# A change to a kernel

A Trainium2 kernel in Tile for eight cores. Each change is traced through the code before it is run; then its result is given, and at the end why.

## The inputs

From the reference program:

~~~python
kernel_name = 'mk_seq_postln_d1_jaxref_r8_450cb3'
_drawn_inputs = setup_float32
def setup_float32(seed: int=0):
    np.random.seed(seed)
    _w = jnp.asarray
    def _L0_attn_setup():
        import jax, jax.numpy as jnp
        import numpy as np
        import math
        EMBED_DIM = 128
        NUM_HEADS = 16
        HEAD_DIM = EMBED_DIM // NUM_HEADS
        key = jax.random.key(0)
        ks = jax.random.split(key, 5)
        B, S, D = (2, 256, EMBED_DIM)
        s = 1.0 / math.sqrt(D)
        x = jax.random.normal(ks[0], (B, S, D), dtype=jnp.float32)
        W_qkv = jax.random.normal(ks[1], (3 * D, D), dtype=jnp.float32) * s
        b_qkv = jax.random.normal(ks[2], (3 * D,), dtype=jnp.float32) * 0.01
        W_out = jax.random.normal(ks[3], (D, D), dtype=jnp.float32) * s
        b_out = jax.random.normal(ks[4], (D,), dtype=jnp.float32) * 0.01
        return {'x': x, 'W_qkv': W_qkv, 'b_qkv': b_qkv, 'W_out': W_out, 'b_out': b_out}
    _L0_attn_in = _L0_attn_setup()
    def _L0_ffn_setup():
        import jax, jax.numpy as jnp
        import numpy as np
        TOP_K = 8
        key = jax.random.key(0)
        ks = jax.random.split(key, 6)
        B, S, D, F, E = (2, 128, 128, 64, 64)
        x = jax.random.normal(ks[0], (B, S, D), dtype=jnp.float32)
        centroids = jax.random.normal(ks[1], (E, D), dtype=jnp.float32) * 0.05
        expert_biases = jnp.zeros((E,), dtype=jnp.float32)
        Ws_up = jax.random.normal(ks[2], (D, F), dtype=jnp.float32) / np.sqrt(D)
        Ws_down = jax.random.normal(ks[3], (F, D), dtype=jnp.float32) / np.sqrt(F)
        W_up = jax.random.normal(ks[4], (E, D, F), dtype=jnp.float32) / np.sqrt(D)
        W_down = jax.random.normal(ks[5], (E, F, D), dtype=jnp.float32) / np.sqrt(F)
        return {'x': x, 'centroids': centroids, 'expert_biases': expert_biases, 'Ws_up': Ws_up, 'Ws_down': Ws_down, 'W_up': W_up, 'W_down': W_down}
    _L0_ffn_in = _L0_ffn_setup()
    _d = {'L0_attn_x': _L0_attn_in['x'], 'L0_attn_W_qkv': _L0_attn_in['W_qkv'], 'L0_attn_b_qkv': _L0_attn_in['b_qkv'], 'L0_attn_W_out': _L0_attn_in['W_out'], 'L0_attn_b_out': _L0_attn_in['b_out'], 'L0_ffn_centroids': _L0_ffn_in['centroids'], 'L0_ffn_expert_biases': _L0_ffn_in['expert_biases'], 'L0_ffn_Ws_up': _L0_ffn_in['Ws_up'], 'L0_ffn_Ws_down': _L0_ffn_in['Ws_down'], 'L0_ffn_W_up': _L0_ffn_in['W_up'], 'L0_ffn_W_down': _L0_ffn_in['W_down']}
    _x0 = _d['L0_attn_x']
    _d['L0_attn_x'] = jax.random.normal(jax.random.fold_in(jax.random.key(0), 1), (4, 1024, 128), dtype=_x0.dtype)
    del _x0
    return _d
def setup_float32(seed=0):
    import zlib
    import numpy as np
    out = dict(_drawn_inputs(seed))
    spreads = {'L0_ffn_expert_biases': (0.0, 0.1)}
    factors = {}
    for name, (base, spread) in spreads.items():
        noise = np.random.default_rng([zlib.crc32(name.encode()), seed]).standard_normal(out[name].shape)
        drawn = base * np.exp(spread * noise) if base else spread * noise
        out[name] = jnp.asarray(drawn.astype(out[name].dtype))
    for name, factor in factors.items():
        out[name] = (out[name] * factor).astype(out[name].dtype)
    return out
def setup_inputs():
    return {k: jnp.asarray(v).astype(jnp.bfloat16) for k, v in setup_float32(0).items()}
~~~

## The kernel

This version passes the check below. Parts that the changes do not touch are left out, as marked.

~~~python
from collections import deque
from itertools import chain
import numpy as np
import ml_dtypes
import concourse.bass as bass
import concourse.tile as tile
from concourse import mybir
from concourse.masks import make_identity
BF = mybir.dt.bfloat16
F32 = mybir.dt.float32
ACTF = mybir.ActivationFunctionType
ALU = mybir.AluOpType
AX = mybir.AxisListType
ET = mybir.EngineType
S = 1024
H = 16
E = 64
NQ = 512
GROUPS = [(0, 256), (256, 128), (384, 128)]
NA = 384
MOE_ORDER = {ET.PE, ET.Activation, ET.DVE}
KD = 9
KF = 32
RT8 = float(np.sqrt(8.0))
SHIFT = 40.0
SMAX = 96.0
RDEN_HI = float(np.exp(8.0 + SHIFT))
DEN_HI = float(np.exp(80.0))
DIST = [(SMAX + 8.0 + 24.0) * 2.0 ** (0.5 * h) for h in range(H)]
NB = 6
TORD = (3, 2, 1, 0)
def input_shard_spec():
    return {"L0_attn_x": (("core_a", "core_b"), None, None)}
def _bf(a):
    return np.asarray(a, dtype=np.float32).astype(ml_dtypes.bfloat16)
def _tables():
# ... lines 37 to 62 left out
    pt = np.zeros((8, 128, 256), np.float32)
# ... lines 64 to 68 left out
    return ct, _bf(tabs), _bf(mask), _bf(pt)
def _segments(q0, q1, hp):
    segs = []
    dist = max(DIST[hp], DIST[hp + 1])
# ... lines 73 to 85 left out
    units, cur, used = [], [], 0
# ... lines 87 to 99 left out
def kernel(tc, ins, outs):
# ... lines 101 to 110 left out
    slope_d = nc.inline_tensor(
        np.concatenate([np.tile(slopes[None, :], (128, 1)), ((rows >= 0) & (rows < KD)).astype(np.float32)], axis=1), name="slope_tab"
# ... lines 113 to 116 left out
    cw_d = [nc.dram_tensor(f"cw_scratch{g}", [2, 32, n], BF) for g, (_, n) in enumerate(GROUPS[:-1])]
# ... lines 118 to 123 left out
    ):
        def st(shape, dt, name):
            return cst.tile(shape, dt, name=name)
        xs = st([128, 8, 128], BF, "xs")
        pt = st([128, 256], BF, "pt")
        wq = st([128, 3, 128], BF, "wq")
        idb = st([128, 128], BF, "idb")
# ... lines 131 to 135 left out
        wo = st([128, 128], BF, "wo")
        bvc = st([128, 1], BF, "bvc")
        boutb = st([128, 128], BF, "boutb")
        cen = st([64, 128], BF, "cen")
# ... lines 140 to 168 left out
        wpad = st([128, 2, 4, 128], BF, "wpad")
# ... lines 170 to 174 left out
        vaug = st([128, 8, H, 32], BF, "vaug")
# ... lines 176 to 193 left out
        idf = st([128, 128], F32, "idf")
        pf = st([128, 128], F32, "pf")
        cvec = st([128, 3, 4], F32, "cvec")
        xT = st([128, S], BF, "xT")
        qT = st([128, 2, 4, NQ], BF, "qT")
        kT = st([128, 4, S], BF, "kT")
        wvo = st([128, 2, 128], BF, "wvo")
# ... lines 201 to 206 left out
        cenT = st([128, 64], F32, "cenT")
        biasb = st([128, 128], F32, "biasb")
        cwb = [st([128, 32, n], BF, f"cwb{g}") for g, (_, n) in enumerate(GROUPS[:-1])]
        at = [st([128, n // 128, H, 8], BF, f"at{g}") for g, (_, n) in enumerate(GROUPS)]
        osb_all = st([128, 4, NQ], F32, "osb")
        osb = [osb_all[:, :, c0:c0 + n] for c0, n in GROUPS]
        def s_tile(name):
            return psS.tile([128, 2, 512], F32, name=name, tag="S")
        sus = []
        for g, (c0, n) in enumerate(GROUPS):
# ... lines 217 to 224 left out
        for i, (g, t, us, _, _) in enumerate(sus):
# ... lines 226 to 228 left out
        def scores(i):
            g, t, us, _, _ = sus[i]
            tiles = []
            work = [[], []]
            for hh in range(2):
                if us[hh] is None:
                    tiles.append(None)
                    continue
                sp = s_tile("sp")
                tiles.append(sp)
                for kb, a, b, kind, off in us[hh][0]:
                    for e in range(2):
                        work[hh].append((sp[:, e, off:off + b - a], 32 * (2 * hh + e), kb, a, b, kind))
            for j in range(0, max(len(w) for w in work), 2):
                for hh in range(2):
                    for o, r0, kb, a, b, kind in work[hh][j:j + 2]:
                        kk = KD if kind == "d" else KF
                        nc.tensor.matmul(
                            o, lhsT=kT[r0:r0 + kk, t, kb * 128:(kb + 1) * 128],
                            rhs=qT[r0:r0 + kk, 1 if kind == "m" else 0, t, a:b],
                            start=True, stop=True,
                        )
            return tiles
        def exps(i, tiles):
            g, t, us, _, _ = sus[i]
            ps = []
            for hh in range(2):
                if us[hh] is None:
                    ps.append(None)
                    continue
                unit, used = us[hh]
                p = wk.tile([128, 2, 512], BF, name="p", tag="p", bufs=8)
                nc.scalar.activation(p[:, :, 0:used], tiles[hh][:, :, 0:used], ACTF.Exp, scale=float(1.0 / RT8))
                ps.append(p)
            return ps
        def masks(i, ps):
            g, t, us, _, _ = sus[i]
            for hh in range(2):
                if us[hh] is None:
                    continue
                hp = 4 * t + 2 * hh
                p = ps[hh]
                for kb, a, b, kind, off in us[hh][0]:
                    if kind == "d":
                        m0 = a - 128 * kb
                        nc.vector.tensor_mul(
                            p[:, :, off:off + b - a], p[:, :, off:off + b - a], mask[:, hp:hp + 2, m0:m0 + b - a]
                        )
        def exact_attention():
            dist = wk.tile([128, 1920], F32, name="dist", tag="dist", bufs=1)
            nc.sync.dma_start(out=dist[:], in_=dist_d[:, :])
            slope = wk.tile([128, H + 4], F32, name="slope", tag="slope", bufs=1)
            nc.sync.dma_start(out=slope[:], in_=slope_d[:, :])
            osx = wk.tile([32, H, 128], F32, name="osx", tag="osx", bufs=1)
            with tc.For_i(0, 4) as jj:
                with tc.For_i(0, 4) as t, tc.For_i(0, 4) as gi:
                    qm = wk.tile([128, 128], BF, name="xqm", tag="xqm", bufs=1)
# ... lines 286 to 289 left out
                    vt = wk.tile([128, 8, 32], BF, name="xvt", tag="xvt", bufs=1)
# ... lines 291 to 297 left out
                    sb = wk.tile([128, 2, 512], F32, name="xsb", tag="xsb", bufs=1)
# ... lines 299 to 302 left out
                    mx = wk.tile([128, 1], F32, name="xmx", tag="xmx")
                    nc.vector.tensor_reduce(mx[:], sb[:].rearrange("p a n -> p (a n)"), axis=AX.X, op=ALU.max)
                    nc.vector.tensor_scalar(mx[:], mx[:], -1.0 / RT8, None, op0=ALU.mult)
                    p = wk.tile([128, 2, 512], BF, name="p", tag="p", bufs=8)
                    nc.scalar.activation(p[:], sb[:], ACTF.Exp, bias=mx[:], scale=1.0 / RT8)
                    tp = psS.tile([128, 8, 128], BF, name="xtp", tag="S")
# ... lines 309 to 311 left out
                    p2 = wk.tile([128, 8, 128], BF, name="p", tag="p", bufs=8)
                    nc.vector.tensor_copy(p2[:], tp[:])
                    o = psO.tile([32, 128], F32, name="xo", tag="O")
# ... lines 315 to 331 left out
        def norm_out(dn, j0, nt):
            stats = wk.tile([128, nt, 6], F32, name="stats2", tag="stats2")
            mv = wk.tile([128, nt, 2], F32, name="mv2", tag="mv2")
            for j in range(nt):
                nc.vector.bn_stats(stats[:, j, :], dn[:, j, :])
                nc.vector.bn_aggr(mv[:, j, :], stats[:, j, :])
            rstd = rstd_of(mv, nt)
            yield
            for j in range(nt):
                nc.vector.tensor_scalar(
                    res[:, j0 + j, :], dn[:, j, :], mv[:, j, 0:1], rstd[:, j:j + 1], op0=ALU.subtract, op1=ALU.mult
                )
# ... lines 344 to 347 left out
        def shared(g0, c0, n, shs=None):
            sh = s_tile("sh")[0:64, 0, 0:n]
            nc.tensor.matmul(sh, lhsT=wsu[:], rhs=x1b[:, c0:c0 + n], start=True, stop=True)
            if shs is None:
                shs = wk.tile([64, n], BF, name=f"shs{g0}", tag=f"shs{g0}", bufs=1)
            nc.scalar.activation(shs[:], sh, ACTF.Silu)
            return shs
        def up(k, hs=None):
            g, u = mu[k]
            c0, n = GROUPS[g]
            npu = 1024 // n
            uv = s_tile("up")[:].rearrange("p a b -> p (a b)").rearrange("p (i n) -> p i n", n=n)
            for i in range(npu):
                pr = u * npu + i
                nc.tensor.matmul(
                    uv[:, i, :], lhsT=wu[:, 2 * pr:2 * pr + 2, :].rearrange("p e f -> p (e f)"),
                    rhs=x1b[:, c0:c0 + n], start=True, stop=True,
                )
            if hs is None:
                hs = wk.tile([128, npu, n], BF, name="hs", tag="hs", bufs=5)
            nc.scalar.activation(hs[:], uv, ACTF.Silu)
            return hs
# ... lines 370 to 383 left out
        def gate(k, hs, gs=None, bv=None):
            g, u = mu[k]
            c0, n = GROUPS[g]
            npu = 1024 // n
            if gs is None:
                gs = wk.tile([128, npu, n], BF, name="gs", tag="gs", bufs=4)
            if g < len(cwb):
                nc.vector.tensor_mul(gs[:], hs[:], cwb[g][:, u * npu:(u + 1) * npu, :])
            else:
                nc.vector.tensor_mul(gs[:], hs[:], bv)
            return gs
# ... lines 395 to 446 left out
        with tc.manual_schedule(engines={ET.PE, ET.Activation, ET.DVE}):
            nc.scalar.activation(warm[:], warm[:], ACTF.Exp)
            wu0 = s_tile("wu0")
            def warm_up(k):
                for _ in range(k):
                    nc.tensor.matmul(wu0[:, 0, :], lhsT=zero[:, 0:128], rhs=zero[:], start=True, stop=True)
            warm_up(6)
            wT = psM.tile([128, 3, 128], BF, name="wT", tag="M")
# ... lines 455 to 463 left out
            for half in range(2):
# ... lines 465 to 474 left out
                if half == 0:
                    for c in range(2):
                        nc.vector.tensor_copy(
                            xT[:, 256 * c:256 * c + 256].rearrange("d (p b) -> d b p", b=4),
                            xps[0].rearrange("d (b p) -> d b p", b=4)[:, :, 64 * c:64 * c + 64],
                        )
                    bp = psO.tile([128, 4, 2], F32, name="bp", tag="O")
                    for t in range(4):
                        nc.tensor.matmul(bp[:, t, :], lhsT=idpad[:, t, :], rhs=bcol[:], start=True, stop=True)
                    for w, a in ((0, 1), (1, 0), (2, 0)):
                        nc.vector.tensor_add(cvec[:, w, :], ctab[:, w, :], bp[:, :, a])
                    k0 = s_tile("k0")
                    for c in (0, 256):
                        nc.tensor.matmul(k0[:, 0, c:c + 256], lhsT=wpad[:, 1, TORD[0], :], rhs=xT[:, c:c + 256], start=True, stop=True)
                        nc.tensor.matmul(k0[:, 1, c:c + 256], lhsT=wpad[:, 0, TORD[0], :], rhs=xT[:, c:c + 256], start=True, stop=True)
            for _ in range(2):
                nc.tensor.matmul(xpt[:, 1, :], lhsT=zero[:, 0:128], rhs=zero[:], start=True, stop=True)
            nc.scalar.copy(
                xT[:, 512:1024].rearrange("d (p b) -> d b p", b=4), xps[1].rearrange("d (b p) -> d b p", b=4)
            )
            def evac_k(t, ps, c0, a, b):
                nc.vector.scalar_tensor_tensor(
                    kT[:, t, c0 + a:c0 + b], ps[:, a:b], cvec[:, 0, t:t + 1], tabs[:, c0 + a:c0 + b], op0=ALU.add, op1=ALU.add
                )
            def proj_k(t, c0, ps):
                nc.tensor.matmul(ps, lhsT=wpad[:, 1, t, :], rhs=xT[:, c0:c0 + 512], start=True, stop=True)
                evac_k(t, ps, c0, 0, 512)
            def evac_q(t, ps, w, a, b):
                nc.vector.scalar_tensor_tensor(
                    qT[:, w, t, a:b], ps[:, a:b], cvec[:, 1 + w, t:t + 1], tabs[:, S + a:S + b],
                    op0=ALU.add, op1=ALU.add if w == 0 else ALU.subtract,
                )
            def proj_v(half, ps):
                for j in range(4):
                    kb = half * 4 + j
                    nc.tensor.matmul(
                        ps[:, j * 128:(j + 1) * 128], lhsT=xT[:, kb * 128:(kb + 1) * 128], rhs=wvo[:, 0, :], start=True, stop=True
                    )
                nc.vector.tensor_copy(
                    vaug[:, half * 4:half * 4 + 4, :, 0:8], ps.rearrange("p (b h m) -> p b h m", b=4, m=8)
                )
            q0 = k0[:, 1, :]
            evac_k(TORD[0], k0[:, 0, :], 0, 0, 256)
            for w in range(2):
                evac_q(TORD[0], q0, w, 0, 256)
            tiles = scores(0)
            evac_k(TORD[0], k0[:, 0, :], 0, 256, 512)
            m1 = psM.tile([128, 512], F32, name="m1", tag="M")
            proj_v(0, m1[:])
            for w in range(2):
                evac_q(TORD[0], q0, w, 256, 512)
            def fill_setup():
                ps = psM.tile([128, 512], F32, name="f", tag="M")
                proj_k(TORD[0], 512, ps[:])
                nc.vector.tensor_copy(idf[:], idb[:])
                yield 0.8
                ps = psM.tile([128, 512], F32, name="f", tag="M")
                proj_v(1, ps[:])
                yield 0.81
                for t in TORD[1:]:
                    ps = psM.tile([128, 512], F32, name="f", tag="M")
                    proj_k(t, 0, ps[:])
                    yield 0.82
                    ps = psM.tile([128, 512], F32, name="f", tag="M")
                    nc.tensor.matmul(ps[:], lhsT=wpad[:, 0, t, :], rhs=xT[:, 0:512], start=True, stop=True)
                    for w in range(2):
                        evac_q(t, ps[:], w, 0, 512)
                    yield 1.6
                    ps = psM.tile([128, 512], F32, name="f", tag="M")
                    proj_k(t, 512, ps[:])
                    yield 0.83
                for t in range(2):
                    nc.gpsimd.tensor_mul(sqq[:, t, :], qT[:, 0, t, :], qT[:, 0, t, :])
                    nc.gpsimd.tensor_mul(sqk[:, t, :], kT[:, t, :], kT[:, t, :])
                nc.vector.tensor_add(pf[:], pt[:, 0:128], pt[:, 128:256])
                nc.gpsimd.tensor_copy(sel[:], idb[0:64, 0:64].unsqueeze(2).broadcast_to([64, E, 64]))
                ps = psM.tile([128, 128], BF, name="f", tag="M")
                nc.tensor.transpose(ps[:], wo[:], idb[:])
                nc.vector.tensor_copy(wvo[:, 1, :], ps[:])
                bvr = wk.tile([128, 128], BF, name="bvr", tag="bvr")
                nc.vector.tensor_copy(bvr[:], bvc[:].broadcast_to([128, 128]))
                yield 1.2
                ps = psM.tile([128, 128], F32, name="f", tag="M")
                nc.tensor.matmul(ps[:], lhsT=bvr[:], rhs=wvo[:, 1, :], start=True, stop=True)
                nc.vector.tensor_add(biasb[:], ps[:], boutb[:])
                yield 0.8
                ps = psM.tile([128, 64], BF, name="f", tag="M")
                nc.tensor.transpose(ps[:], cen[:], idb[0:64, 0:64])
                nc.vector.tensor_copy(cenT[:], ps[:])
                yield 0.8
            def guard():
                onesb = tabs[:, S + NQ:].rearrange("p (t h) -> p t h", t=2)
                top = wk.tile([NB, 4], F32, name="gtop", tag="gtop")
                for i, sq in enumerate((sqq, sqk[:, :, 0:512], sqk[:, :, 512:1024])):
                    ps = psM.tile([NB, 512], F32, name="f", tag="M")
                    for t in range(2):
                        nc.tensor.matmul(ps[:], lhsT=onesb[:, t, :], rhs=sq[:, t, :], start=t == 0, stop=t == 1)
                    nc.vector.tensor_reduce(top[:, i:i + 1], ps[:], axis=AX.X, op=ALU.max)
                    yield 1.1
                nc.vector.tensor_max(top[:, 1:2], top[:, 1:2], top[:, 2:3])
                nc.vector.tensor_mul(top[:, 3:4], top[:, 0:1], top[:, 1:2])
                nc.vector.tensor_scalar(okn[:], top[:, 3:4], 8.0 * SMAX * SMAX, None, op0=ALU.is_le)
                yield 1.1
                ps = psM.tile([1, 1], F32, name="f", tag="M")
                nc.tensor.matmul(ps[:], lhsT=okn[:], rhs=onev[0:NB], start=True, stop=True)
                nc.vector.tensor_scalar(lim[:, 0:64], ps[:].broadcast_to([1, 64]), float(NB), DEN_HI, op0=ALU.is_equal, op1=ALU.mult)
                yield 1.1
            def check():
                ps = s_tile("f")[0:1, 0, 0:128]
                nc.tensor.matmul(ps, lhsT=onef[:], rhs=dens[:].rearrange("p w j h o -> p (w j h o)"), start=True, stop=True)
                yield
                junk = wk.tile([1, 128], F32, name="junk", tag="junk", bufs=1)
                nc.vector.scalar_tensor_tensor(
                    junk[:], ps, 1.0, lim[:], op0=ALU.mult, op1=ALU.is_le, accum_out=flagi[:]
                )
            def norm_t(g, ta, tb, check_it=False):
                nt = GROUPS[g][1] // 128
                m = tb - ta
                ot = psM.tile([128, nt, m, 128], F32, name="ot", tag="M")
                for t in range(ta, tb):
                    for j in range(nt):
                        nc.tensor.transpose(ot[:, j, t - ta, :], osb[g][:, t, j * 128:(j + 1) * 128], idf[:])
                ov = ot[:].rearrange("p j t (g m) -> p j (t g) m", m=32)
                j0 = GROUPS[g][0] // 128
                rden = dens[:, 1, j0:j0 + nt, 4 * ta:4 * tb, :]
                nc.vector.reciprocal(rden, ov[:, :, :, 8:9])
                nc.vector.tensor_copy(dens[:, 0, j0:j0 + nt, 4 * ta:4 * tb, :], ov[:, :, :, 8:9])
                chk = check() if check_it else iter(())
                next(chk, None)
                nc.vector.tensor_mul(
                    at[g][:, :, 4 * ta:4 * tb, :], ov[:, :, :, 0:8], rden.broadcast_to([128, nt, 4 * m, 8])
                )
                next(chk, None)
            def norm_step(g, t):
                norm_t(g, t, 4)
                yield 1.7
            def pre_post(g):
                nt = GROUPS[g][1] // 128
                norm_t(g, 0, {0: 2, 1: 4, 2: 1}[g], g == 2)
                yield (1.7 if nt == 2 else 1.1)
                aT = psM.tile([128, nt, 128], BF, name="aT", tag="M")
                for j in range(nt):
                    nc.tensor.transpose(aT[:, j, :], at[g][:, j].rearrange("p h m -> p (h m)"), idb[:])
                attT = attT2 if g == 2 else wk.tile([128, nt, 128], BF, name="attT", tag="attT")
                nc.vector.tensor_copy(attT[:], aT[:])
                return attT
            def fill_post(g):
                c0, n = GROUPS[g]
# ... lines 623 to 626 left out
                else:
                    attT = yield from pre_post(g)
                    yield 0.8
                z = psM.tile([128, nt, 128], F32, name="z", tag="M")
                for j in range(nt):
                    jj = j0 + j
                    nc.tensor.matmul(z[:, j, :], lhsT=xT[:, 128 * jj:128 * jj + 128], rhs=idb[:], start=True, stop=False)
                    nc.tensor.matmul(z[:, j, :], lhsT=attT[:, j, :], rhs=wvo[:, 1, :], start=False, stop=True)
                zsb = wk.tile([128, nt, 128], F32, name="zsb", tag="zsb")
                nc.vector.tensor_add(zsb[:], z[:], biasb[:].unsqueeze(1).broadcast_to([128, nt, 128]))
                stats = wk.tile([128, nt, 6], F32, name="stats", tag="stats")
                mv = wk.tile([128, nt, 2], F32, name="mv", tag="mv")
# ... lines 639 to 642 left out
                yield (2.4 if nt == 2 else 1.6)
# ... lines 644 to 647 left out
                yield (0.8 if nt == 2 else 0.5)
                xt = psM.tile([128, nt, 128], F32, name="xt", tag="M")
                for j in range(nt):
                    nc.tensor.transpose(xt[:, j, :], x1[:, j0 + j, :], pf[:])
                nc.vector.tensor_copy(x1T[:, c0:c0 + n], xt[:].rearrange("p j q -> p (j q)"))
                nc.vector.tensor_copy(x1b[:, c0:c0 + n], x1T[:, c0:c0 + n])
                yield 1.0
                af = psM.tile([128, nt, E], F32, name="af", tag="M")
                for j in range(nt):
                    nc.tensor.matmul(
                        af[:, j, :], lhsT=x1T[:, c0 + j * 128:c0 + (j + 1) * 128], rhs=cenT[:], start=True, stop=True
                    )
                sg = wk.tile([128, nt, E], F32, name="sg", tag="sg")
                nc.scalar.activation(sg[:], af[:], ACTF.Tanh, scale=0.5)
                bi = wk.tile([128, nt, E], F32, name="bi", tag="bi")
                nc.vector.tensor_add(bi[:], af[:], ebias[:].unsqueeze(1).broadcast_to([128, nt, E]))
                top = wk.tile([128, nt, 8], F32, name="top", tag="top")
                rep = wk.tile([128, nt, E], F32, name="rep", tag="rep")
# ... lines 666 to 670 left out
                msk = wk.tile([128, nt, E], F32, name="msk", tag="msk")
                nc.vector.tensor_tensor(msk[:], rep[:], bi[:], op=ALU.not_equal)
                yield 1.2
                w2 = wk.tile([128, nt, E], F32, name="w2", tag="w2")
                nc.vector.tensor_scalar(sg[:], sg[:], 0.5, 0.5, op0=ALU.mult, op1=ALU.add)
                nc.vector.tensor_mul(w2[:], sg[:], msk[:])
                sm = wk.tile([128, nt, 1], F32, name="sm", tag="sm")
# ... lines 678 to 680 left out
                cw = wk.tile([128, nt, E], BF, name="cw", tag="cw")
                nc.vector.tensor_mul(cw[:], w2[:], sm[:].broadcast_to([128, nt, E]))
                yield (2.6 if nt == 2 else 2.0)
                cT = psM.tile([64, nt, 128], BF, name="cT", tag="M")
                for j in range(nt):
                    nc.tensor.transpose(cT[:, j, :], cw[:, j, :], idb[:])
                nc.vector.tensor_copy(cwT[:, c0:c0 + n], cT[:].rearrange("p j q -> p (j q)"))
                if g == 0:
                    spread(g)
                yield 0.6
            def spread(g):
                    c0, n = GROUPS[g]
                    nc.sync.dma_start(out=cw_d[g][:, :, :].rearrange("two i n -> i two n"), in_=cwT[:, c0:c0 + n])
                    for e2 in range(2):
                        nc.sync.dma_start(
                            out=cwb[g][64 * e2:64 * e2 + 64].rearrange("p i n -> p (i n)"),
                            in_=cw_d[g][e2].rearrange("i n -> (i n)").unsqueeze(0).partition_broadcast(64),
                        )
            def rstd_of(mv, nt):
                vpe = wk.tile([128, nt], F32, name="vpe", tag="vpe")
                nc.vector.tensor_scalar(vpe[:], mv[:, :, 1], 1e-5, None, op0=ALU.add)
                rstd = wk.tile([128, nt], F32, name="rstd", tag="rstd")
                nc.gpsimd.tensor_tensor(rstd[:], vpe[:], nhalf[:, 0:nt], op=ALU.pow)
                return rstd
            fills = deque([fill_setup()])
            background = guard()
            def fill_step():
                while fills:
                    d = next(fills[0], None)
                    if d is not None:
                        return d
                    fills.popleft()
                return 0.0
            def add_fill(gen):
                fills.append(gen)
            pend = deque()
            def retire():
                i, ps = pend.popleft()
                pvs(i, ps)
                g, t, _, _, lst = sus[i]
                if lst and (g, t) == (0, 2):
                    return norm_step(g, t)
                if lst and t == TORD[-1] and g < 2:
                    return fill_post(g)
                return iter(())
            oacc["bank"] = psO.tile([128, 2, 256], F32, name="o", tag="O")
            oacc["turn"] = 0
            oacc[0] = oacc["bank"][:, 1, :]
            clock = 0.0
            ready = [0.0, 20.0]
            def keep_busy(cols):
                while cols > 0:
                    n = oacc[0].shape[1]
                    nc.tensor.matmul(
                        oacc[0], lhsT=zero[:, 0:128], rhs=xT[:, 0:n], start="live" not in oacc, stop=True, skip_group_check=True
                    )
                    cols -= n
            def slot(now):
                if fills and ready[0] <= now:
                    ready[0] = now + fill_step()
                    return True
                if ready[1] <= now:
                    d = next(background, None)
                    ready[1] = now + (d or 0.0)
                    return d is not None
                return False
            for i in range(len(sus)):
                span = sum(0.17 + u[1] / 700.0 for u in sus[i][2] if u is not None)
                ps = exps(i, tiles)
                if len(pend) == 2:
                    add_fill(retire())
                done = slot(clock)
                if i + 1 < len(sus):
                    tiles = scores(i + 1)
                if not done or span > 1.2:
                    done = slot(clock + 0.5 * span) or done
                used = sum(u[1] for u in sus[i][2] if u is not None)
                keep_busy(1100.0 * span - used - (200 if done and i > 4 else 0) + (768 if i < 5 else 0))
                masks(i, ps)
                pend.append((i, ps))
                clock += span
            for _ in background:
                pass
            retire()
            fill_step()
            keep_busy(512)
            norm_t(2, 1, 4)
            retire()
            keep_busy(256)
            fill_step()
            ahead = [up(0)]
            while fills:
                fill_step()
# ... lines 774 to 786 left out
        with tc.manual_schedule(engines=MOE_ORDER):
            spread(1)
            def fill_out(g):
                c0, n = GROUPS[g]
                ds = wk.tile([128, n], F32, name="dsa", tag="dsa", bufs=2)
                nc.vector.tensor_add(ds[:], dn_a[0][:, c0:c0 + n], x1T[:, c0:c0 + n])
                yield
                dt = s_tile("dta")[:, 0, 0:n].rearrange("p (j d) -> p j d", d=128)
                for j in range(n // 128):
                    nc.tensor.transpose(dt[:, j, :], ds[:, j * 128:(j + 1) * 128], idf[:])
                yield from norm_out(dt, c0 // 128, n // 128)
                send(g)
                yield
            def open_b(shs):
                dn = psM.tile([128, 1, 128], F32, name="dnb", tag="M")
                nc.tensor.matmul(dn[:, 0, :], lhsT=pf[:], rhs=x1[:, NA // 128, :], start=True, stop=False, skip_group_check=True)
                nc.tensor.matmul(dn[:, 0, :], lhsT=shs[:], rhs=wsd[:], start=False, stop=False, skip_group_check=True)
                dn_b[0] = dn
            def post_b():
                c0, n = GROUPS[2]
                j = c0 // 128
                z = psM.tile([128, 1, 128], F32, name="z", tag="M")
                nc.tensor.matmul(z[:, 0, :], lhsT=xT[:, 128 * j:128 * j + 128], rhs=idb[:], start=True, stop=False)
                nc.tensor.matmul(z[:, 0, :], lhsT=attT2[:, 0, :], rhs=wvo[:, 1, :], start=False, stop=True)
                zsb = wk.tile([128, 128], F32, name="zsb", tag="zsb")
                nc.vector.tensor_add(zsb[:], z[:, 0, :], biasb[:])
                stats = wk.tile([128, 6], F32, name="stats", tag="stats")
                mv = wk.tile([128, 1, 2], F32, name="mv", tag="mv")
# ... lines 815 to 822 left out
                xt = psM.tile([128, 128], F32, name="xt", tag="M")
# ... lines 824 to 828 left out
                af = psM.tile([128, E], F32, name="af", tag="M")
                nc.tensor.matmul(af[:], lhsT=x1T[:, c0:c0 + n], rhs=cenT[:], start=True, stop=True)
                yield
                bi = wk.tile([128, E], F32, name="bi", tag="bi")
                nc.vector.tensor_add(bi[:], af[:], ebias[:])
                sg = wk.tile([128, E], F32, name="sg", tag="sg")
                nc.scalar.activation(sg[:], af[:], ACTF.Tanh, scale=0.5)
                top = wk.tile([128, 8], F32, name="top", tag="top")
                rep = wk.tile([128, E], F32, name="rep", tag="rep")
                nc.vector.max(top[:], bi[:])
                nc.vector.match_replace(out=rep[:], in_to_replace=top[:], in_values=bi[:], imm_value=-3.0e38)
                msk = wk.tile([128, E], F32, name="msk", tag="msk")
# ... lines 841 to 843 left out
                w2 = wk.tile([128, E], F32, name="w2", tag="w2")
                sm = wk.tile([128, 1], F32, name="sm", tag="sm")
# ... lines 846 to 850 left out
                cw = wk.tile([128, E], BF, name="cw", tag="cw")
                nc.vector.tensor_scalar(cw[:], w2[:], sm[:, 0:1], None, op0=ALU.mult)
                yield
                cT = psM.tile([64, 128], BF, name="cT", tag="M")
# ... lines 855 to 858 left out
            def moe():
# ... lines 860 to 865 left out
                def fill_out_b():
                    yield from norm_out(dn_b[0], NA // 128, 1)
                    send(lastg)
                    yield
                def u():
                    k = nu - left_up[0]
                    if k < nu:
                        hs.append(up(k))
                        left_up[0] -= 1
                def g(bv=None):
                    k = len(gs)
                    gs[k] = gate(k, hs.popleft(), bv=bv)
                def d(k):
                    down(k, gs[k])
                    gr = mu[k][0]
                    left[gr] -= 1
                    if left[gr] == 0:
                        outs_.append(fill_out_b() if gr == lastg else fill_out(gr))
                def p():
                    next(post, None)
                def o():
                    for it in list(outs_):
                        if next(it, 0) == 0:
                            outs_.remove(it)
# ... lines 890 to 893 left out
                dn_a[0] = psO.tile([128, NA], F32, name="dna", tag="O")
# ... lines 895 to 930 left out
            def send(k):
                ev, (c0, n) = every[k], GROUPS[k]
                cc.remote_dma_broadcast_einops(
                    ev[:], res[:].rearrange("p j d -> p (j d)")[:, c0:c0 + n],
                    remote_sem=cc.sems[k], repeat="R p f -> S p R f",
                )
            def store(cc, k):
                ev, (c0, n) = every[k], GROUPS[k]
                cc.wait_inc(cc.sems[k], 16, acquire=[ev[:]])
                for j in range(n // 128):
                    jj = c0 // 128 + j
                    for hf in range(2):
                        dj = jj if hf == 0 else 3 - jj
                        src = ev[:, :, j * 128:(j + 1) * 128].rearrange("p (b hf) d -> p b hf d", hf=2)
                        (nc.sync if hf == 0 else nc.scalar).dma_start(out=o4[:, :, hf, dj, :], in_=src[:, :, hf, :])
# ... lines 946 to 951 left out
~~~

## The check

Each version is built for the chip and then run in the instruction-level simulator with its race detector on. The run must end, and the outputs must be finite and agree with the reference within bounds. A version can fail by a data race, a semaphore race, a deadlock, NaN or inf, wrong values, a read of memory that it has not written, or a refusal by the build. The simulator fills memory that was never written with NaN and refuses most reads of bytes that still belong to an earlier tile. Tile gives a tile its slot at its first write; tiles of one tag take their slots in the order in which the code first writes them, while other ready work may be reordered; a deadlock over slots is found when the kernel is built.

## Change 1, to the kernel above

~~~diff
--- before.py
+++ after.py
@@ -504,15 +504,18 @@
                     qT[:, w, t, a:b], ps[:, a:b], cvec[:, 1 + w, t:t + 1], tabs[:, S + a:S + b],
                     op0=ALU.add, op1=ALU.add if w == 0 else ALU.subtract,
                 )
-            def proj_v(half, ps):
+            def evac_v(half, ps):
+                nc.vector.tensor_copy(
+                    vaug[:, half * 4:half * 4 + 4, :, 0:8], ps.rearrange("p (b h m) -> p b h m", b=4, m=8)
+                )
+            def proj_v(half, ps, late=False):
                 for j in range(4):
                     kb = half * 4 + j
                     nc.tensor.matmul(
                         ps[:, j * 128:(j + 1) * 128], lhsT=xT[:, kb * 128:(kb + 1) * 128], rhs=wvo[:, 0, :], start=True, stop=True
                     )
-                nc.vector.tensor_copy(
-                    vaug[:, half * 4:half * 4 + 4, :, 0:8], ps.rearrange("p (b h m) -> p b h m", b=4, m=8)
-                )
+                if not late:
+                    evac_v(half, ps)
             q0 = k0[:, 1, :]
             evac_k(TORD[0], k0[:, 0, :], 0, 0, 256)
             for w in range(2):
@@ -521,47 +524,57 @@
             evac_k(TORD[0], k0[:, 0, :], 0, 256, 512)
             m1 = psM.tile([128, 512], F32, name="m1", tag="M")
             proj_v(0, m1[:])
+            nc.vector.tensor_copy(idf[:], idb[:])
             for w in range(2):
                 evac_q(TORD[0], q0, w, 256, 512)
             def fill_setup():
-                ps = psM.tile([128, 512], F32, name="f", tag="M")
-                proj_k(TORD[0], 512, ps[:])
-                nc.vector.tensor_copy(idf[:], idb[:])
-                yield 0.8
-                ps = psM.tile([128, 512], F32, name="f", tag="M")
-                proj_v(1, ps[:])
-                yield 0.81
-                for t in TORD[1:]:
+                def k_step(t, c0):
                     ps = psM.tile([128, 512], F32, name="f", tag="M")
-                    proj_k(t, 0, ps[:])
-                    yield 0.82
+                    nc.tensor.matmul(ps[:], lhsT=wpad[:, 1, t, :], rhs=xT[:, c0:c0 + 512], start=True, stop=True)
+                    yield
+                    evac_k(t, ps[:], c0, 0, 512)
+                    yield
+                def q_step(t):
                     ps = psM.tile([128, 512], F32, name="f", tag="M")
                     nc.tensor.matmul(ps[:], lhsT=wpad[:, 0, t, :], rhs=xT[:, 0:512], start=True, stop=True)
+                    yield
                     for w in range(2):
                         evac_q(t, ps[:], w, 0, 512)
-                    yield 1.6
+                    yield
+                def v_step():
                     ps = psM.tile([128, 512], F32, name="f", tag="M")
-                    proj_k(t, 512, ps[:])
-                    yield 0.83
+                    proj_v(1, ps[:], True)
+                    yield
+                    evac_v(1, ps[:])
+                    yield
+                yield from k_step(TORD[0], 512)
+                yield from k_step(TORD[1], 0)
+                yield from q_step(TORD[1])
+                yield from v_step()
+                yield from k_step(TORD[1], 512)
+                for t in TORD[2:]:
+                    yield from k_step(t, 0)
+                    yield from q_step(t)
+                    yield from k_step(t, 512)
                 for t in range(2):
                     nc.gpsimd.tensor_mul(sqq[:, t, :], qT[:, 0, t, :], qT[:, 0, t, :])
                     nc.gpsimd.tensor_mul(sqk[:, t, :], kT[:, t, :], kT[:, t, :])
-                nc.vector.tensor_add(pf[:], pt[:, 0:128], pt[:, 128:256])
                 nc.gpsimd.tensor_copy(sel[:], idb[0:64, 0:64].unsqueeze(2).broadcast_to([64, E, 64]))
-                ps = psM.tile([128, 128], BF, name="f", tag="M")
-                nc.tensor.transpose(ps[:], wo[:], idb[:])
-                nc.vector.tensor_copy(wvo[:, 1, :], ps[:])
+                ps = psM.tile([128, 256], BF, name="f", tag="M")
+                nc.tensor.transpose(ps[:, 0:128], wo[:], idb[:])
+                nc.tensor.transpose(ps[:, 128:192], cen[:], idb[0:64, 0:64])
+                yield
+                nc.vector.tensor_copy(wvo[:, 1, :], ps[:, 0:128])
+                nc.vector.tensor_copy(cenT[:], ps[:, 128:192])
                 bvr = wk.tile([128, 128], BF, name="bvr", tag="bvr")
                 nc.vector.tensor_copy(bvr[:], bvc[:].broadcast_to([128, 128]))
-                yield 1.2
+                yield
                 ps = psM.tile([128, 128], F32, name="f", tag="M")
                 nc.tensor.matmul(ps[:], lhsT=bvr[:], rhs=wvo[:, 1, :], start=True, stop=True)
+                nc.vector.tensor_add(pf[:], pt[:, 0:128], pt[:, 128:256])
+                yield
                 nc.vector.tensor_add(biasb[:], ps[:], boutb[:])
-                yield 0.8
-                ps = psM.tile([128, 64], BF, name="f", tag="M")
-                nc.tensor.transpose(ps[:], cen[:], idb[0:64, 0:64])
-                nc.vector.tensor_copy(cenT[:], ps[:])
-                yield 0.8
+                yield
             def guard():
                 onesb = tabs[:, S + NQ:].rearrange("p (t h) -> p t h", t=2)
                 top = wk.tile([NB, 4], F32, name="gtop", tag="gtop")
@@ -569,16 +582,18 @@
                     ps = psM.tile([NB, 512], F32, name="f", tag="M")
                     for t in range(2):
                         nc.tensor.matmul(ps[:], lhsT=onesb[:, t, :], rhs=sq[:, t, :], start=t == 0, stop=t == 1)
+                    yield
                     nc.vector.tensor_reduce(top[:, i:i + 1], ps[:], axis=AX.X, op=ALU.max)
-                    yield 1.1
+                    yield
                 nc.vector.tensor_max(top[:, 1:2], top[:, 1:2], top[:, 2:3])
                 nc.vector.tensor_mul(top[:, 3:4], top[:, 0:1], top[:, 1:2])
                 nc.vector.tensor_scalar(okn[:], top[:, 3:4], 8.0 * SMAX * SMAX, None, op0=ALU.is_le)
-                yield 1.1
+                yield
                 ps = psM.tile([1, 1], F32, name="f", tag="M")
                 nc.tensor.matmul(ps[:], lhsT=okn[:], rhs=onev[0:NB], start=True, stop=True)
+                yield
                 nc.vector.tensor_scalar(lim[:, 0:64], ps[:].broadcast_to([1, 64]), float(NB), DEN_HI, op0=ALU.is_equal, op1=ALU.mult)
-                yield 1.1
+                yield
             def check():
                 ps = s_tile("f")[0:1, 0, 0:128]
                 nc.tensor.matmul(ps, lhsT=onef[:], rhs=dens[:].rearrange("p w j h o -> p (w j h o)"), start=True, stop=True)
@@ -587,13 +602,14 @@
                 nc.vector.scalar_tensor_tensor(
                     junk[:], ps, 1.0, lim[:], op0=ALU.mult, op1=ALU.is_le, accum_out=flagi[:]
                 )
-            def norm_t(g, ta, tb, check_it=False):
+            def norm_g(g, ta, tb, check_it=False):
                 nt = GROUPS[g][1] // 128
                 m = tb - ta
                 ot = psM.tile([128, nt, m, 128], F32, name="ot", tag="M")
                 for t in range(ta, tb):
                     for j in range(nt):
                         nc.tensor.transpose(ot[:, j, t - ta, :], osb[g][:, t, j * 128:(j + 1) * 128], idf[:])
+                yield
                 ov = ot[:].rearrange("p j t (g m) -> p j (t g) m", m=32)
                 j0 = GROUPS[g][0] // 128
                 rden = dens[:, 1, j0:j0 + nt, 4 * ta:4 * tb, :]
@@ -605,16 +621,20 @@
                     at[g][:, :, 4 * ta:4 * tb, :], ov[:, :, :, 0:8], rden.broadcast_to([128, nt, 4 * m, 8])
                 )
                 next(chk, None)
+            def norm_t(*a):
+                for _ in norm_g(*a):
+                    pass
             def norm_step(g, t):
-                norm_t(g, t, 4)
-                yield 1.7
+                yield from norm_g(g, t, 4)
+                yield
             def pre_post(g):
                 nt = GROUPS[g][1] // 128
-                norm_t(g, 0, {0: 2, 1: 4, 2: 1}[g], g == 2)
-                yield (1.7 if nt == 2 else 1.1)
+                yield from norm_g(g, 0, {0: 2, 1: 4, 2: 1}[g], g == 2)
+                yield
                 aT = psM.tile([128, nt, 128], BF, name="aT", tag="M")
                 for j in range(nt):
                     nc.tensor.transpose(aT[:, j, :], at[g][:, j].rearrange("p h m -> p (h m)"), idb[:])
+                yield
                 attT = attT2 if g == 2 else wk.tile([128, nt, 128], BF, name="attT", tag="attT")
                 nc.vector.tensor_copy(attT[:], aT[:])
                 return attT
@@ -626,12 +646,13 @@
                     attT = attT2
                 else:
                     attT = yield from pre_post(g)
-                    yield 0.8
+                    yield
                 z = psM.tile([128, nt, 128], F32, name="z", tag="M")
                 for j in range(nt):
                     jj = j0 + j
                     nc.tensor.matmul(z[:, j, :], lhsT=xT[:, 128 * jj:128 * jj + 128], rhs=idb[:], start=True, stop=False)
                     nc.tensor.matmul(z[:, j, :], lhsT=attT[:, j, :], rhs=wvo[:, 1, :], start=False, stop=True)
+                yield
                 zsb = wk.tile([128, nt, 128], F32, name="zsb", tag="zsb")
                 nc.vector.tensor_add(zsb[:], z[:], biasb[:].unsqueeze(1).broadcast_to([128, nt, 128]))
                 stats = wk.tile([128, nt, 6], F32, name="stats", tag="stats")
@@ -640,23 +661,25 @@
                     nc.vector.bn_stats(stats[:, j, :], zsb[:, j, :])
                     nc.vector.bn_aggr(mv[:, j, :], stats[:, j, :])
                 rstd = rstd_of(mv, nt)
-                yield (2.4 if nt == 2 else 1.6)
+                yield
                 for j in range(nt):
                     nc.vector.tensor_scalar(
                         x1[:, j0 + j, :], zsb[:, j, :], mv[:, j, 0:1], rstd[:, j:j + 1], op0=ALU.subtract, op1=ALU.mult
                     )
-                yield (0.8 if nt == 2 else 0.5)
+                yield
                 xt = psM.tile([128, nt, 128], F32, name="xt", tag="M")
                 for j in range(nt):
                     nc.tensor.transpose(xt[:, j, :], x1[:, j0 + j, :], pf[:])
+                yield
                 nc.vector.tensor_copy(x1T[:, c0:c0 + n], xt[:].rearrange("p j q -> p (j q)"))
                 nc.vector.tensor_copy(x1b[:, c0:c0 + n], x1T[:, c0:c0 + n])
-                yield 1.0
+                yield
                 af = psM.tile([128, nt, E], F32, name="af", tag="M")
                 for j in range(nt):
                     nc.tensor.matmul(
                         af[:, j, :], lhsT=x1T[:, c0 + j * 128:c0 + (j + 1) * 128], rhs=cenT[:], start=True, stop=True
                     )
+                yield
                 sg = wk.tile([128, nt, E], F32, name="sg", tag="sg")
                 nc.scalar.activation(sg[:], af[:], ACTF.Tanh, scale=0.5)
                 bi = wk.tile([128, nt, E], F32, name="bi", tag="bi")
@@ -670,7 +693,7 @@
                     )
                 msk = wk.tile([128, nt, E], F32, name="msk", tag="msk")
                 nc.vector.tensor_tensor(msk[:], rep[:], bi[:], op=ALU.not_equal)
-                yield 1.2
+                yield
                 w2 = wk.tile([128, nt, E], F32, name="w2", tag="w2")
                 nc.vector.tensor_scalar(sg[:], sg[:], 0.5, 0.5, op0=ALU.mult, op1=ALU.add)
                 nc.vector.tensor_mul(w2[:], sg[:], msk[:])
@@ -680,14 +703,15 @@
                 nc.vector.reciprocal(sm[:], sm[:])
                 cw = wk.tile([128, nt, E], BF, name="cw", tag="cw")
                 nc.vector.tensor_mul(cw[:], w2[:], sm[:].broadcast_to([128, nt, E]))
-                yield (2.6 if nt == 2 else 2.0)
+                yield
                 cT = psM.tile([64, nt, 128], BF, name="cT", tag="M")
                 for j in range(nt):
                     nc.tensor.transpose(cT[:, j, :], cw[:, j, :], idb[:])
+                yield
                 nc.vector.tensor_copy(cwT[:, c0:c0 + n], cT[:].rearrange("p j q -> p (j q)"))
                 if g == 0:
                     spread(g)
-                yield 0.6
+                yield
             def spread(g):
                     c0, n = GROUPS[g]
                     nc.sync.dma_start(out=cw_d[g][:, :, :].rearrange("two i n -> i two n"), in_=cwT[:, c0:c0 + n])
@@ -702,15 +726,15 @@
                 rstd = wk.tile([128, nt], F32, name="rstd", tag="rstd")
                 nc.gpsimd.tensor_tensor(rstd[:], vpe[:], nhalf[:, 0:nt], op=ALU.pow)
                 return rstd
-            fills = deque([fill_setup()])
-            background = guard()
+            fills = deque([fill_setup(), guard()])
             def fill_step():
                 while fills:
-                    d = next(fills[0], None)
-                    if d is not None:
-                        return d
-                    fills.popleft()
-                return 0.0
+                    try:
+                        next(fills[0])
+                        return True
+                    except StopIteration:
+                        fills.popleft()
+                return False
             def add_fill(gen):
                 fills.append(gen)
             pend = deque()
@@ -726,8 +750,6 @@
             oacc["bank"] = psO.tile([128, 2, 256], F32, name="o", tag="O")
             oacc["turn"] = 0
             oacc[0] = oacc["bank"][:, 1, :]
-            clock = 0.0
-            ready = [0.0, 20.0]
             def keep_busy(cols):
                 while cols > 0:
                     n = oacc[0].shape[1]
@@ -735,42 +757,31 @@
                         oacc[0], lhsT=zero[:, 0:128], rhs=xT[:, 0:n], start="live" not in oacc, stop=True, skip_group_check=True
                     )
                     cols -= n
-            def slot(now):
-                if fills and ready[0] <= now:
-                    ready[0] = now + fill_step()
-                    return True
-                if ready[1] <= now:
-                    d = next(background, None)
-                    ready[1] = now + (d or 0.0)
-                    return d is not None
-                return False
             for i in range(len(sus)):
                 span = sum(0.17 + u[1] / 700.0 for u in sus[i][2] if u is not None)
                 ps = exps(i, tiles)
                 if len(pend) == 2:
                     add_fill(retire())
-                done = slot(clock)
+                fill_step()
                 if i + 1 < len(sus):
                     tiles = scores(i + 1)
-                if not done or span > 1.2:
-                    done = slot(clock + 0.5 * span) or done
+                fill_step()
                 used = sum(u[1] for u in sus[i][2] if u is not None)
-                keep_busy(1100.0 * span - used - (200 if done and i > 4 else 0) + (768 if i < 5 else 0))
+                keep_busy(1100.0 * span - used - 200 + (512 if i < 3 else 0))
                 masks(i, ps)
                 pend.append((i, ps))
-                clock += span
-            for _ in background:
-                pass
             retire()
             fill_step()
             keep_busy(512)
+            fill_step()
             norm_t(2, 1, 4)
             retire()
+            fill_step()
             keep_busy(256)
             fill_step()
             ahead = [up(0)]
-            while fills:
-                fill_step()
+            while fill_step():
+                pass
             ahead.append(up(1))
             for _ in pre_post(2):
                 pass
~~~

### Trace

1. Hunks in order.
 - `proj_v` is split into matmuls and `evac_v` (PSUM to `vaug`).
 - `idf` is now copied before `fill_setup`.
 - `fill_setup` is cut into `k_step`, `q_step` and `v_step`. Each writes a `psM` tile of tag "M", yields, then evacuates. The `wo` and `cen` transposes share one [128, 256] BF tile, and `pf` is written later.
 - `guard` yields between its matmuls and its reads of tag "M".
 - `norm_t` becomes generator `norm_g` with a yield after the transposes into `ot` (tag "M"). `norm_t(*a)` drains it.
 - `pre_post` and `fill_post` yield after the PE writes of `aT`, `z`, `xt`, `af` and `cT`.
 - `guard` joins the `fills` queue; `slot`, `clock`, `ready` and the drain of `background` go.
 - Each loop trip makes two unconditional `fill_step()` calls, and the tail gains two more. The `keep_busy` amounts change.

2. Early K data. With 256 queries in group 0, a 512-column unit holds two key blocks. `scores(0)` reads kb 0 and 1, evacuated before it. `scores(1)` reads kb 2 and 3, whose `evac_k(TORD[0], k0[:, 0, :], 0, 256, 512)` also precedes it. Trip 0 makes step 1 (matmul for 512..1023), `scores(1)`, then step 2 (evacuation). `scores(2)`, with kb 4 and 5, comes in trip 1 after step 3. On this packing (`_units` is partly left out) no read comes before its write.

3. The other tables. For TORD[1], K is written by step 4 and Q by step 6; `scores(4)` comes in trip 3 after step 7. `evac_v(1, ...)` is step 8, the end of trip 3; unit 2, the first to use kb 4, is retired at the head of trip 4. K 512.. for TORD[1] is step 10, ahead of `scores(6)` in trip 5. t=1 is ready at steps 12, 14 and 16, with `scores(8)` after step 15; t=0 is ready at 18, 20 and 22, with `scores(12)` after step 23. The writers come first.

4. Operands. The joint tile is 512 bytes per partition, within one bank. `cen` [64, 128] gives [128, 64], which fits columns 128..191. `idf` is written before any `norm_g`, `pf` at step 25 before the first `xt`, and `cenT` at step 24 before the first `af`. `lim` is written in `guard`, before `check` runs in `pre_post(2)`. Closed.

5. How many slots has tag "M"? The pool lines are left out, so the code must bound it. An S tile [128, 2, 512] F32 takes two banks of 2 KiB. `k0` is an S tile, and `scores(0)` writes an `sp` for each of hh 0 and 1 while `k0` is still needed. The last read of `k0` is `evac_q(TORD[0], q0, w, 256, 512)`, on DVE behind the evacuation of `m1`, whose matmuls follow `scores(0)` on PE. For the passing kernel to finish with both hh present (both pairs of t=3 have full reach), three S slots are needed: six banks. The PSUM page gives eight banks, so "O" and "M" have one each. Splitting one "O" bank by hand in `oacc["bank"]` agrees.

6. With one slot, may a second "M" tile be written while a fill sits between its PE write and its DVE read? Within the loop, only the front of `fills` writes "M"; `retire` just runs `pvs` and queues a generator. One generator at a time means each tile is evacuated before the next one is written. The exception is the direct call `norm_t(2, 1, 4)` after the loop, which writes `ot`. The question is where the front fill stands there.

7. Yield counts.
 - `fill_setup`: 10 + 12 + 4 = 26.
 - `guard`: 3 × 2 + 1 + 2 = 9.
 - `norm_step(0, 2)`: 2.
 - `fill_post`: norm transposes 1, norm done 2, `aT` 3, `attT` 4, `z` 5, `rstd` 6, `x1` 7, `xt` 8, `x1b` 9, `af` 10, `msk` 11, `cw` 12, `cT` 13, `cwT` 14.

 Unseen lines of `fill_post` add none: an old bare `yield` would have made the old `fill_step` drop the generator, and every valued one is in the diff. The sum before `fill_post(1)` is 26 + 9 + 2 + 14 = 51.

8. Trips of the loop. `_segments` and `_units` are partly left out, so the count is estimated from `DIST` = 128 · 2^(h/2), key blocks of 128 and units of 512 columns. Reach per pair: hp 0 181, hp 2 362, hp 4 724, from hp 6 everything.
 - Group 0 (q 0..255): t=3, 2 and 1 have 2048 columns in their larger pair, 4 units each. t=0, hp 2: 256 × 3 + 234 + 106 = 1108, 3 units. Sum 15.
 - Group 1 (q 256..383): 1024 columns, 2 units each for t=3, 2, 1; t=0, hp 2: 640 + 105 = 745, 2 units. Sum 8.
 - Group 2 (q 384..511): 2, 2, 2; t=0, hp 2: 105 + 640 + 105 = 850, 2 units. Sum 8.

 Total 31.

9. Does the queue ever run empty? `norm_step` arrives in trip 9 and `fill_post(0)` in trip 16, before step 33; the first 35 steps are setup and guard. `fill_post(1)` arrives when trip 24 retires unit 22, before step 49. No call is wasted, so 31 trips make 62 steps, and `fill_post(1)` stands at 62 − 51 = 11.

10. The tail: `retire()`, `fill_step()` goes to 12 (`cw`), `keep_busy(512)`, the added `fill_step()` goes to 13: `nc.tensor.transpose(cT[:, j, :], cw[:, j, :], idb[:])`, then a yield. `cT` holds the "M" slot and its reader, `nc.vector.tensor_copy(cwT[:, c0:c0 + n], ...)`, is not yet issued. `norm_t(2, 1, 4)` comes next and writes `ot`.

11. The chain: the `ot` transposes need the slot, freed only by the `cwT` copy on DVE. That copy comes in the `fill_step()` after `norm_t`, behind `nc.vector.reciprocal(rden, ov[...])`, which waits for `ot`. PE and DVE are under `manual_schedule`, so the order stays as written. That is a cycle over slots.

12. How far does this hang on 31? The position before `norm_t` is 2·len − 49, always odd. Positions 1, 3, 5 and 13 hold an "M" tile; 7, 9 and 11 do not, and from 32 trips on the fill is done. At 29 or 30 trips there is no hold. The old code evacuated each fill tile within its own step, so it had no such state.

13. The rest. `pre_post(2)` is drained after `while fill_step()`, so nothing is held there; its `check` uses tag "S". `up(0)` reads `x1b` of group 0, written at step 46. `keep_busy` only adds zeros, as before. These close.

14. Weighing: values and first writes hold up. The one fault is `cT` held across the direct call `norm_t(2, 1, 4)`; given one "M" slot and 31 trips it occurs on every schedule and would be found at build. The estimates of slots and trips carry the remaining doubt. A deadlock over the "M" slot is the forecast.

Verdict before the run: it deadlocks (chance of passing: 21 in 100).

### Result

The version deadlocked.

~~~text
concourse.bass_interp.DeadlockException: Deadlock detected!
Tile ot_1590 (needed by I-1591, InstMatmult from kernel.py::611) is waiting for a slot of tag 'M' of pool 'psM' (bufs=1); all of that tag's slots are held by cT_1588.
If the tiles on a line above must be live at the same time, raise bufs= for their tag or give some of them another tag.
Core 0, ins I-1592, InstMatmult from kernel.py::611 deadlocked waiting for instruction I-1591, InstMatmult from kernel.py::611 to start in instruction I-1592
Core 0, ins I-1593, InstMatmult from kernel.py::611 deadlocked waiting for instruction I-1591, InstMatmult from kernel.py::611 to start in instruction I-1593
Core 0, ins I-1594, InstReciprocal from kernel.py::616 deadlocked waiting for instruction I-1592, InstMatmult from kernel.py::611 to complete in instruction I-1594
Core 0, ins I-1594, InstReciprocal from kernel.py::616 deadlocked waiting for instruction I-1591, InstMatmult from kernel.py::611 to complete in instruction I-1594
Core 0, ins I-1595, InstTensorCopy from kernel.py::617 deadlocked waiting for instruction I-1592, InstMatmult from kernel.py::611 to complete in instruction I-1595
Core 0, ins I-1595, InstTensorCopy from kernel.py::617 deadlocked waiting for instruction I-1591, InstMatmult from kernel.py::611 to complete in instruction I-1595
Core 0, ins I-1595, InstTensorCopy from kernel.py::617 deadlocked waiting for instruction I-
~~~

## Trying a fix

Step 10 found this fault. Of the message's tiles, `cT_1588` is group 1's `cT` at position 13 of `fill_post(1)`, and `ot_1590` belongs to `norm_t(2, 1, 4)`. The line `(bufs=1)` confirms step 5; the missing DVE reader is the `cwT` copy, position 14.

~~~diff
--- before.py
+++ after.py
@@ -775,4 +775,5 @@
             keep_busy(512)
             fill_step()
+            fill_step()
             norm_t(2, 1, 4)
             retire()
~~~

One more `fill_step()` brings `fill_post(1)` from 13 to 14, so DVE has the `cwT` copy before the reciprocal of `ot`, and the single slot comes free. At the printed places no other direct writer of tag "M" meets a held fill: `pre_post(2)` runs after the drain. No tile or byte is added. The later calls find the generator finished and return False. What remains is a fault in left-out lines that the deadlock hid. Chance of passing: 86 in 100.

The patched version was refused by the build.

~~~text
(TensorScalarPtr: I-1631)Source Kernel "test_kernel:timed_kernel"File "kernel.py",line 602 [INTERNAL_ERROR] [NCC_IXCG995] DveReadAccumulator output must be a floating-point type, but it is Dtype::int32 - Please open a support ticket at https:/issues/new. You may also be able to obtain more information using the 'XLA_IR_DEBUG' and 'XLA_HLO_DEBUG' environment variables.
~~~

### A second try, on top of the first

The run shows the first fault gone: no deadlock over tag "M" is reported, and the build now refuses another instruction, which that message did not reach. The new message names I-1631, line 602, code NCC_IXCG995. The hunk header `+602,14` puts line 602 at `nc.vector.scalar_tensor_tensor(` in `check`, whose `accum_out=flagi[:]` is int32 by the message. The Trainium skill's page on DVE scalar operands and state says that the accumulator read fails a type check on int32 tensors. Change 1 leaves this statement as it was; the printed lines do not show why it was accepted before. A repair can supply a floating-point accumulator output and keep the integer in `flagi` for its reader, likely in left-out lines. So the sum goes to an F32 tile, and `tensor_copy` converts it. No other printed line has `accum_out`.

~~~diff
--- before.py
+++ after.py
@@ -600,7 +600,9 @@
                 yield
                 junk = wk.tile([1, 128], F32, name="junk", tag="junk", bufs=1)
+                flagf = wk.tile([1, 1], F32, name="flagf", tag="flagf", bufs=1)
                 nc.vector.scalar_tensor_tensor(
-                    junk[:], ps, 1.0, lim[:], op0=ALU.mult, op1=ALU.is_le, accum_out=flagi[:]
-                )
+                    junk[:], ps, 1.0, lim[:], op0=ALU.mult, op1=ALU.is_le, accum_out=flagf[:]
+                )
+                nc.vector.tensor_copy(flagi[:], flagf[:])
             def norm_g(g, ta, tb, check_it=False):
                 nt = GROUPS[g][1] // 128
~~~

The accumulator read now writes F32, and the count of at most 128 comparisons is exact there and as an integer, so `flagi` keeps its value. The copy stands directly after its writer on DVE, and Tile orders both with the later reader. The new tile holds 4 bytes on one partition before padding. The risks are a `flagi` shape other than [1, 1], a lack of space, and another refusal in left-out lines. Chance of passing: 83 in 100.

The patched version passed the check.

The first run's message no longer reports the tag "M" deadlock, and the second passed; the patched version was not run on a chip. The patch cures both faults: the `cwT` copy precedes `norm_t(2, 1, 4)`, and the accumulator writes F32. It keeps the change, but there `cT` and its copy lie in consecutive steps without `keep_busy` between. The [1, 1] shape guesses at left-out lines. The first patch was run without the second, but the second was not run without the first.

## Why change 1 failed

That a slot is free only after its tile's last access, here the read by the `cwT` copy, is Tile's rule, and `manual_schedule` keeps the written order of PE and DVE. Before the change the same direct call was safe, because each fill step copied its tile out before yielding.

With the yields counted in step 7, one more call puts `fill_post(1)` at 2·len − 48, which is 14 for 31 trips, where `cT` has been copied out. An even position is not safe in itself: `xt` is held at 8 and `af` at 10, so with 28 or 29 trips the same extra call would leave a tile held. The patch therefore fits this trip count, which rests on left-out lines.

The second fault has its own rule: a DVE accumulator read is type-checked when the kernel is compiled, and its output has to be floating-point. A plain `tensor_copy` may then convert the value to an integer. The deadlock came up first, so the refusal did not show. The kernel before the change has the same statement and passed; the printed text does not explain that difference.

On a chip. The build stops while the instructions are being ordered, so no program exists and nothing reaches a chip.

The trace in hindsight. Steps 10 and 11 decided the deadlock, naming the very pair of the message: `cT` holding and `ot` waiting. Step 5's inference of a single "M" slot is settled by `bufs=1`.

Step 8 has a slip: by the reckoning that gives 106 columns in group 0, its 105 in groups 1 and 2 should be 106, and the unit counts stay the same. Its 31 units rested on left-out packing code; the tile named fits the count but does not prove it. Step 7's claim that the left-out lines of `fill_post` add no yield also fits.

Step 14 speaks of one fault. The build's later refusal of the int32 accumulator output in `check` is a second one, in a statement that the change does not touch and the trace did not examine for dtype. With both mended, the patched version passed.

To carry over. When a generator step is split between a PSUM write and its evacuation, count where each generator stands at every direct call that writes a tile of the same tag. With one slot, and with the written order kept by `manual_schedule`, the call must not come while a tile is held whose reader is issued only after it, on an engine that waits there for the call's tile. A first error can hide a second, so check the dtype of an accumulator output too.
